# A change to a kernel

A Trainium2 kernel in raw Bass. Each change is traced through the code before it is run; then its result is given, and at the end why.

## The inputs

From the reference program:

~~~python
kernel_name = 'mk_macaron_d1_jaxref_r4_912a2f'
_drawn_inputs = setup_inputs
def setup_inputs(seed: int=0):
    np.random.seed(seed)
    _w = jnp.asarray
    def _L0_attn_setup():
        import jax, jax.numpy as jnp
        import numpy as np
        D_MODEL = 256
        B, S = (4, 512)
        key = jax.random.key(seed)
        k1, k2, k3 = jax.random.split(key, 3)
        scale = 1.0 / np.sqrt(D_MODEL)
        x = jax.random.normal(k1, (B, S, D_MODEL), dtype=jnp.float32)
        Wq = jax.random.normal(k2, (D_MODEL, D_MODEL), dtype=jnp.float32) * scale
        bq = jnp.zeros((D_MODEL,), dtype=jnp.float32)
        Wk = jax.random.normal(k3, (D_MODEL, D_MODEL), dtype=jnp.float32) * scale
        bk = jnp.zeros((D_MODEL,), dtype=jnp.float32)
        return {'x': x, 'Wq': Wq, 'bq': bq, 'Wk': Wk, 'bk': bk}
    _L0_attn_in = _L0_attn_setup()
    def _L0_ffn_setup():
        import jax, jax.numpy as jnp
        import numpy as np
        BLOCK = 16
        _GRID = jnp.array([0.0, 0.5, 1.0, 1.5, 2.0, 3.0, 4.0, 6.0], dtype=jnp.float32)
        _MID = jnp.array([0.25, 0.75, 1.25, 1.75, 2.5, 3.5, 5.0], dtype=jnp.float32)
        def fp4_quant_dequant(x):
            shape = x.shape
            xb = x.reshape(shape[:-1] + (shape[-1] // BLOCK, BLOCK))
            scale = jnp.max(jnp.abs(xb), axis=-1, keepdims=True) / 6.0
            scale = jnp.maximum(scale, jnp.float32(1e-12))
            xn = xb / scale
            idx = jnp.searchsorted(_MID, jnp.abs(xn))
            q = _GRID[idx] * jnp.sign(xn) * scale
            return q.reshape(shape)
        def fp4_linear(x, w):
            xq = fp4_quant_dequant(x)
            wq = fp4_quant_dequant(w)
            return jnp.einsum('bsk,nk->bsn', xq, wq)
        key = jax.random.key(seed)
        k1, k2, k3, k4 = jax.random.split(key, 4)
        H, I = (256, 704)
        x = jax.random.normal(k1, (4, 1024, H), dtype=jnp.float32)
        w_gate = jax.random.normal(k2, (I, H), dtype=jnp.float32) * 0.02
        w_up = jax.random.normal(k3, (I, H), dtype=jnp.float32) * 0.02
        w_down = jax.random.normal(k4, (H, I), dtype=jnp.float32) * 0.02
        return {'x': x, 'w_gate': w_gate, 'w_up': w_up, 'w_down': w_down}
    _L0_ffn_in = _L0_ffn_setup()
    _d = {'L0_attn_x': _L0_attn_in['x'], 'L0_attn_Wq': _L0_attn_in['Wq'], 'L0_attn_bq': _L0_attn_in['bq'], 'L0_attn_Wk': _L0_attn_in['Wk'], 'L0_attn_bk': _L0_attn_in['bk'], 'L0_ffn_w_gate': _L0_ffn_in['w_gate'], 'L0_ffn_w_up': _L0_ffn_in['w_up'], 'L0_ffn_w_down': _L0_ffn_in['w_down']}
    _x0 = _d['L0_attn_x']
    _d['L0_attn_x'] = jax.random.normal(jax.random.fold_in(jax.random.key(seed), 1), (32, 512, 256), dtype=_x0.dtype)
    del _x0
    return _d
def setup_inputs(seed=0):
    import zlib
    import numpy as np
    out = dict(_drawn_inputs(seed))
    spreads = {'L0_attn_bq': (0.0, 0.8), 'L0_attn_bk': (0.0, 0.8)}
    factors = {'L0_ffn_w_gate': 2.695}
    for name, (base, spread) in spreads.items():
        noise = np.random.default_rng([zlib.crc32(name.encode()), seed]).standard_normal(out[name].shape)
        drawn = base * np.exp(spread * noise) if base else spread * noise
        out[name] = jnp.asarray(drawn.astype(out[name].dtype))
    for name, factor in factors.items():
        out[name] = (out[name] * factor).astype(out[name].dtype)
    return out
~~~

## The kernel

This version passes the check below. Parts that the changes do not touch are left out, as marked.

~~~python
from contextlib import ExitStack
import numpy as np
import concourse.bass as bass
from concourse import mybir
F32, F16, BF16, I32 = mybir.dt.float32, mybir.dt.float16, mybir.dt.bfloat16, mybir.dt.int32
ALU = mybir.AluOpType
ACT = mybir.ActivationFunctionType
AX = mybir.AxisListType
P = 128
SEQS, TOKENS, D, FF = 32, 512, 256, 704
FP4_BLOCK = 16
TILES = TOKENS // P
QPS = TILES // 2
DC = D // P
FULL, REST = FF // P, FF % P
HC = 2 * FF // P
FWRAP = FF + P - REST
FB = FF // FP4_BLOCK
XB = TILES * D // FP4_BLOCK
GU = 2 * FF
GU_CUTS = [0, 512, 1024, GU]
EPS = 1e-5
SMALL = 1e-12
TINY = 1e-20
LIFT = 2.0 ** 22
ROUND_MIN = 1.5 * LIFT
EXPONENT, HALF_BIT = 0x7F800000, 0x00400000
SX = 2.0 ** 11
SW = 2.0 ** 12
SH = 2.0 ** 11
SM = 2.0 ** 14
SQ = 2.0 ** 7
SP = 2.0 ** 14
SLOTS = 8
FIRST_IT, LAST_IT = -1, SEQS + 2
LOOP_FROM, LOOP_TO = 3, SEQS - 1
PAIRS = (LOOP_TO - LOOP_FROM) // 2
A_TURNS = (("q0", "afront", 3), ("q1", "afront", 3))
OUT_TURNS = (("att0", "query", 4), ("down0", "duo", 3), ("down1", "duo", 3), ("att1", "query", 4))
AGES = 8
class Slot:
    def __init__(self):
        self.tile = [None] * AGES
        self.duo = [None] * AGES
        self.query = [None] * AGES
        self.front = [None] * AGES
        self.afront = [None] * AGES
def schedule():
    slots = []
    count = dict(tile=0, duo=0, query=0, front=0, afront=0)
    info = {"tile": [], "front": []}
    def start(s, what):
        s.started[what] = count[what]
        count[what] += 1
    for it in range(FIRST_IT, LAST_IT + 1):
        for j in range(SLOTS):
            s = Slot()
            s.it, s.j, s.started = it, j, {}
            if j < TILES and 0 <= it < SEQS:
                start(s, "tile")
                info["tile"].append((1, it, j))
            if j >= TILES and 0 <= it - 2 < SEQS:
                start(s, "tile")
                info["tile"].append((2, it - 2, j - TILES))
            if "tile" in s.started and j % 2 == 1:
                start(s, "duo")
            if j in (0, 2) and 0 <= it - 1 < SEQS:
                start(s, "query")
            if j == 0 and 0 <= it - 2 < SEQS:
                start(s, "front")
                info["front"].append((2, it - 2))
            if j == TILES and 0 <= it + 1 < SEQS:
                start(s, "front")
                info["front"].append((1, it + 1))
            if j == 6 and 0 <= it < SEQS:
                start(s, "afront")
            slots.append(s)
    for i, s in enumerate(slots):
        for k in range(min(AGES, i + 1)):
            past = slots[i - k].started
            s.tile[k], s.query[k], s.duo[k] = past.get("tile"), past.get("query"), past.get("duo")
            s.front[k], s.afront[k] = past.get("front"), past.get("afront")
    for order in (A_TURNS, OUT_TURNS):
        turn = 0
        for name, _, _ in order:
            info[name] = {}
        for s in slots:
            items = dict(tile=s.tile, duo=s.duo, query=s.query, front=s.front, afront=s.afront)
            for name, what, age in order:
                if items[what][age] is not None:
                    info[name][items[what][age]] = turn
                    turn += 1
    return slots, info
class Signal:
    def __init__(self, sem, per_pair):
        self.sem, self.per_pair = sem, per_pair
    def at(self, count, pair):
        return count if pair is None else pair * self.per_pair + count
def walk(engine, slots, emit):
    for s in slots:
        if s.it < LOOP_FROM:
            emit(s, None)
    with engine.Fori(0, PAIRS) as pair:
        for s in slots:
            if LOOP_FROM <= s.it < LOOP_FROM + 2:
                emit(s, pair)
    for s in slots:
        if s.it >= LOOP_TO:
            emit(s, None)
def macaron_kernel(nc, x_in, wq_in, bq_in, wk_in, bk_in, wg_in, wu_in, wd_in, out):
    slots, info = schedule()
    turn_q0, turn_q1, turn_att0, turn_att1 = (info[k] for k in ("q0", "q1", "att0", "att1"))
    turn_down = {2 * m + e: turn for e, k in enumerate(("down0", "down1")) for m, turn in info[k].items()}
    TPP, DPP, QPP, FPP, SPP = 2 * SLOTS, SLOTS, 2 * QPS, 4, 2
    TURNS_A = 2 * SPP
    x_view = x_in.rearrange("s (t p) d -> s p t d", p=P)
    out_view = out.rearrange("s (t p) d -> s p t d", p=P)
    ctx = ExitStack()
    with ctx:
        def sb(name, shape, dt=F32):
            return ctx.enter_context(nc.sbuf_tensor(name, shape, dt))
        def pb(name, shape, dt=F32):
            return ctx.enter_context(nc.psum_tensor(name, shape, dt))
        def sig(name, per_pair=0):
            return Signal(ctx.enter_context(nc.semaphore(name)), per_pair)
        x0 = sb("x0", [P, 2, TILES, D])
        x_later = sb("x_later", [P, 3, 2, TILES, D])
        x1, x2, x3 = (x_later[:, i, :, :, :] for i in range(3))
# ... lines 129 to 133 left out
        MC = DC * D + 2 * DC
        C_COL, V_COL = DC * D, DC * D + DC
# ... lines 136 to 138 left out
        c_col = sb("c_col", [P, DC])
        beta = sb("beta", [P, 1])
        beta16 = sb("beta16", [P, 1])
        gu_unit = sb("gu_unit", [P, 1])
        down_unit = sb("down_unit", [P, 1])
        score_unit = sb("score_unit", [P, 1])
        rho_unit = sb("rho_unit", [P, 1])
        ident = sb("ident", [P, P])
        ident16 = sb("ident16", [P, P], F16)
        own_sp = sb("own_sp", [P, P], F16)
        other_sp = sb("other_sp", [P, P], F16)
        minus_half = sb("minus_half", [P, TILES])
        f_scrap1, f_scrap2, a_scrap1, a_scrap2 = (sb(n, [P, TILES, D], F16)
                                                  for n in ("f_scrap1", "f_scrap2", "a_scrap1", "a_scrap2"))
        f_sum = sb("f_sum", [P, TILES])
        f_ss = sb("f_ss", [P, TILES])
        f_ve = sb("f_ve", [P, TILES])
        f_nm = sb("f_nm", [P, TILES])
        f_rstd = sb("f_rstd", [P, TILES])
# ... lines 158 to 170 left out
        NG = 12
        WCOLS = NG * D + DC * FWRAP
# ... lines 173 to 186 left out
        h_sl = sb("h_sl", [P, 2, 2 * FB, 2], F16)
        h_dq = sb("h_dq", [P, 2, 2, 2 * FF], F16)
        hT = sb("hT", [P, 4, HC, P], F16)
        a_sum = sb("a_sum", [P, TILES])
        a_ss = sb("a_ss", [P, TILES])
        a_ve = sb("a_ve", [P, TILES])
        a_nm = sb("a_nm", [P, TILES])
        a_rstd = sb("a_rstd", [P, TILES])
        a_shift = sb("a_shift", [P, TILES])
        a_xs = sb("a_xs", [P, TILES, D])
        xs_hi = sb("xs_hi", [P, TILES, D], F16)
        xs_lo = sb("xs_lo", [P, TILES, D], F16)
        aT = sb("aT", [P, 2, TILES, DC, P], F16)
        qT = sb("qT", [P, DC, TOKENS])
        qT_hi = sb("qT_hi", [P, DC, TOKENS], F16)
        qT_lo = sb("qT_lo", [P, DC, TOKENS], F16)
        rho = sb("rho", [P, TILES])
        s_nmax = sb("s_nmax", [P, 2])
        s_mneg = sb("s_mneg", [P, 2])
        s_bias = sb("s_bias", [P, 2])
        s_sum = sb("s_sum", [P, 2])
        s_rsum = sb("s_rsum", [P, 2])
        s_scale = sb("s_scale", [P, 2])
        p16 = sb("p16", [P, 2, 2, TOKENS], F16)
        pT = sb("pT", [P, 2, 2, TILES, P], F16)
        w_raw = sb("w_raw", [P, WCOLS])
        w_y = x_later[:, :, :, :, :].rearrange("p i a t d -> p (i a t d)")[:, 0:WCOLS]
        w_am = sb("w_am", [P, WCOLS // FP4_BLOCK])
        w_s = sb("w_s", [P, WCOLS // FP4_BLOCK])
        w_rs = sb("w_rs", [P, WCOLS // FP4_BLOCK])
        w_max = sb("w_max", [P, 4])
        w_gmax = sb("w_gmax", [P, 4])
        w_safe = sb("w_safe", [P, 4])
        w_inv = sb("w_inv", [P, 4])
        w_scale = sb("w_scale", [P, 4])
        wqk = qT[:, :, :].rearrange("p m (c d) -> p m c d", c=DC)
        bqk = sb("bqk", [P, 2, DC])
        gu_ps = pb("gu_ps", [P, 3 * 512])
        tr_a = pb("tr_a", [P, 512])
        sc_ps = pb("sc_ps", [P, 2, 512])
        out_ps = pb("out_ps", [P, 2, 512])
# ... lines 228 to 232 left out
        a_full = sig("a_full", TURNS_A)
        a_free = sig("a_free", TURNS_A)
# ... lines 235 to 241 left out
        out_full = sig("out_full", TPP + 2 * QPP)
# ... lines 243 to 249 left out
        xs_hi_done = sig("xs_hi_done", 2)
# ... lines 251 to 284 left out
        f_rstd_done = sig("f_rstd_done", FPP)
        f_shift_done = sig("f_shift_done", FPP)
        f_xn_done = sig("f_xn_done", FPP * TILES)
        f_xq_done = sig("f_xq_done", FPP)
        f_dh_done = sig("f_dh_done", FPP)
        f_dl_done = sig("f_dl_done", FPP)
        a_rstd_done = sig("a_rstd_done", 2)
        a_shift_done = sig("a_shift_done", 2)
        a_xs_done = sig("a_xs_done", 2 * TILES)
        xs_lo_done = sig("xs_lo_done", 2)
        pool_passed = sig("pool_passed")
        sp_passed = sig("sp_passed")
        w_in = [sig(f"w_in{i}") for i in range(3)]
        w_zero = sig("w_zero")
        consts = sig("consts")
        ident_done = sig("ident_done")
        w_am_done = sig("w_am_done")
        w_s_done = sig("w_s_done")
        w_rs_done = sig("w_rs_done")
# ... lines 304 to 321 left out
        UNITS = [(0, 4 * D), (4 * D, 4 * D), (8 * D, 4 * D), (NG * D, FWRAP), (NG * D + FWRAP, FWRAP)]
        GATE_UP_UNITS = 3
        W_BANKS = 3
        POOL_FRONT = {1: (0, 1, 2), 4: (3,)}
        DVE_FRONT = {1: (0,), 4: (1, 2, 3)}
        ACT_FRONT = {7: (1, 2, 3)}
# ... lines 328 to 334 left out
        GU_TURNS = len(w_turns)
# ... lines 336 to 341 left out
        W_LO = sum(to is not None for _, _, _, to in w_turns)
        def w_bank(u, cols, to=None):
            ap = (sc_ps[:, 0, :], sc_ps[:, 1, :], out_ps[:, 0, :])[u % W_BANKS][:, 0:sum(r for _, r in cols)]
            return ap if to is None or len(to.shape) == 2 else ap.rearrange("p (c o) -> p c o", o=P)
# ... lines 346 to 348 left out
        def blocks(ap, n):
            return ap.rearrange("p (b k) -> p b k", k=FP4_BLOCK)
        def per_block(ap, n):
            return ap.unsqueeze(2).broadcast_to([P, n, FP4_BLOCK])
        def twice(ap, n):
            return ap.unsqueeze(2).broadcast_to([P, n, 2])
        def pairs(ap):
            return ap.rearrange("p (b k e) -> p b k e", k=FP4_BLOCK // 2, e=2)
        def per_pair(ap, n):
            return ap.unsqueeze(2).broadcast_to([P, n, FP4_BLOCK // 2, 2])
        def duo_pairs(ap):
            return ap.rearrange("p i (b k e) -> p i b k e", k=FP4_BLOCK // 2, e=2)
        def duo_q(ap):
            return ap.rearrange("p (i b k e) -> p i b k e", i=2, k=FP4_BLOCK // 2, e=2)
        def duo_scale(ap):
            return ap.rearrange("p (i b) e -> p i b e", i=2).unsqueeze(3).broadcast_to([P, 2, FB, FP4_BLOCK // 2, 2])
        def out_bank(turn):
            return out_ps[:, turn % 2, 0:D]
# ... lines 367 to 398 left out
            def turn_probs(a, i, pair):
                sp.wait_ge(p_lo_done.sem, p_lo_done.at(2 * a + i + 1, pair))
                sp.sem_inc(sp_passed.sem, 1)
                if pair is not None or a >= 1:
                    sp.wait_ge(out_full.sem, out_full.at((turn_att0, turn_att1)[i][a - 1] + 1, pair))
                    sp.sem_inc(sp_passed.sem, 1)
                sp.dma_start_transpose(pT[:, i, :, :, :].rearrange("p h t k -> p (h t) k"),
                                       p16[:, i, :, :].rearrange("p h d -> p (h d)")).then_inc(pT_in[i].sem, 16)
            def emit(s, pair):
                if s.j == 0 and 1 <= s.it + 1 < SEQS:
                    b = s.it + 1
                    if b >= 2:
                        last = [n for n, (ffn, seq, t) in enumerate(info["tile"]) if (ffn, seq, t) == (1, b - 2, TILES - 1)][0]
                        sp.wait_ge(out_added.sem, out_added.at(turn_down[last] + 1, pair))
                    at = b if pair is None else pair * 2 + b
                    sp.dma_start(x0[:, b % 2, :, :], x_view[at] if pair is None else
                                 x_view[bass.ds(at, 1)].rearrange("s p t d -> (s p) t d")).then_inc(x_loaded[b % 2].sem, 16)
                if s.j == 3 and 0 <= s.it - 3 < SEQS:
                    b = s.it - 3
                    last = [n for n, (ffn, seq, t) in enumerate(info["tile"]) if (ffn, seq, t) == (2, b, TILES - 1)][0]
                    sp.wait_ge(out_added.sem, out_added.at(turn_down[last] + 1, pair))
                    at = b if pair is None else pair * 2 + b
                    sp.dma_start(out_view[at] if pair is None else
                                 out_view[bass.ds(at, 1)].rearrange("s p t d -> (s p) t d"),
                                 x3[:, b % 2, :, :]).then_inc(stored[b % 2].sem, 16)
                if s.front[2] is not None:
                    f = s.front[2]
                    sp.wait_ge(f_dl_done.sem, f_dl_done.at(f + 1, pair))
                    sp.sem_inc(sp_passed.sem, 1)
                    if pair is not None or f >= 2:
                        sp.wait_ge(gu_full.sem, gu_full.at(3 * TILES * (f - 1), pair))
                        sp.sem_inc(sp_passed.sem, 1)
                    sp.dma_start_transpose(xT[:, f % 2, :, :, :, :].rearrange("p h t c k -> p (h t c) k"),
                                           f_dq[:, :, :].rearrange("p h d -> p (h d)")).then_inc(xT_in[f % 2].sem, 16)
                if s.query[3] is not None:
                    turn_probs(s.query[3], 0, pair)
                if s.afront[2] is not None:
                    turn_tokens(s.afront[2], 0, pair)
                if s.duo[1] is not None:
                    m = s.duo[1]
                    sp.wait_ge(dl_done.sem, dl_done.at(m + 1, pair))
                    sp.sem_inc(sp_passed.sem, 1)
                    if pair is not None or m >= 2:
                        sp.wait_ge(out_full.sem, out_full.at(turn_down[2 * m - 4] + 1, pair))
                        sp.sem_inc(sp_passed.sem, 1)
                    sp.dma_start_transpose(hT[:, 2 * (m % 2) + 0, :, :],
                                           h_dq[:, m % 2, 0, :]).then_inc(hT_in[2 * (m % 2) + 0].sem, 16)
                if s.duo[1] is not None:
                    m = s.duo[1]
                    sp.wait_ge(dl_done.sem, dl_done.at(m + 1, pair))
                    sp.sem_inc(sp_passed.sem, 1)
                    if pair is not None or m >= 2:
                        sp.wait_ge(out_full.sem, out_full.at(turn_down[2 * m - 3] + 1, pair))
                        sp.sem_inc(sp_passed.sem, 1)
                    sp.dma_start_transpose(hT[:, 2 * (m % 2) + 1, :, :],
                                           h_dq[:, m % 2, 1, :]).then_inc(hT_in[2 * (m % 2) + 1].sem, 16)
                if s.afront[2] is not None:
                    turn_tokens(s.afront[2], 1, pair)
                if s.query[3] is not None:
                    turn_probs(s.query[3], 1, pair)
# ... lines 459 to 462 left out
        def _(pool):
            g = nc.gpsimd
            def emit(s, pair):
                if s.afront[3] is not None:
                    b = s.afront[3]
                    pool.wait_ge(xs_hi_done.sem, xs_hi_done.at(b + 1, pair))
                    if pair is not None or b >= 1:
                        pool.wait_ge(aT_in.sem, aT_in.at(32 * b, pair))
                    g.tensor_tensor(xs_lo[:, :, :], a_xs[:, :, :], xs_hi[:, :, :], ALU.subtract).then_inc(xs_lo_done.sem, 1)
                if s.front[3] is not None:
                    f = s.front[3]
                    pool.wait_ge(f_rs_done.sem, f_rs_done.at(f + 1, pair))
                    if pair is not None or f >= 1:
                        pool.wait_ge(f_t_done.sem, f_t_done.at(f, pair))
                    g.tensor_tensor(blocks(f_xq[:, :], XB), blocks(f_xn[:, :], XB),
                                    per_block(f_rs[:, :], XB), ALU.mult).then_inc(f_xq_done.sem, 1)
                if s.afront[2] is not None:
                    b = s.afront[2]
                    pool.wait_ge(a_ss_done.sem, a_ss_done.at(TILES * (b + 1), pair))
                    pool.sem_inc(pool_passed.sem, 1)
                    g.tensor_scalar(a_ve[:, :], a_ss[:, :], SX ** -2 / D, EPS * SX ** -2, ALU.mult, ALU.add).then_inc(a_ve_done.sem, 1)
                    pool.wait_ge(a_ve_done.sem, a_ve_done.at(b + 1, pair))
                    if pair is not None or b >= 1:
                        pool.wait_ge(a_xs_done.sem, a_xs_done.at(TILES * b, pair))
                    g.tensor_tensor(a_rstd[:, :], a_ve[:, :], minus_half[:, :], ALU.pow).then_inc(a_rstd_done.sem, 1)
                    pool.wait_ge(a_rstd_done.sem, a_rstd_done.at(b + 1, pair))
                    pool.wait_ge(a_nm_done.sem, a_nm_done.at(2 * b + 2, pair))
                    if pair is not None or b >= 1:
                        pool.wait_ge(a_xs_done.sem, a_xs_done.at(TILES * b, pair))
                    g.tensor_tensor(a_shift[:, :], a_nm[:, :], a_rstd[:, :], ALU.mult).then_inc(a_shift_done.sem, 1)
                if s.duo[2] is not None:
                    m = s.duo[2]
                    pool.wait_ge(rs_done.sem, rs_done.at(m + 1, pair))
                    g.tensor_tensor(blocks(hid2[:, m % 2, :], 2 * FB), blocks(hid2[:, m % 2, :], 2 * FB),
                                    per_block(h_rs[:, m % 2, 0:2 * FB], 2 * FB), ALU.mult).then_inc(xq_done.sem, 1)
                if s.front[1] is not None:
                    f = s.front[1]
                    pool.wait_ge(f_ss_done.sem, f_ss_done.at(TILES * (f + 1), pair))
                    pool.sem_inc(pool_passed.sem, 1)
                    g.tensor_scalar(f_ve[:, :], f_ss[:, :], 1.0 / D, EPS, ALU.mult, ALU.add).then_inc(f_ve_done.sem, 1)
                    pool.wait_ge(f_ve_done.sem, f_ve_done.at(f + 1, pair))
                    if pair is not None or f >= 1:
                        pool.wait_ge(f_xn_done.sem, f_xn_done.at(TILES * f, pair))
                    g.tensor_tensor(f_rstd[:, :], f_ve[:, :], minus_half[:, :], ALU.pow).then_inc(f_rstd_done.sem, 1)
                    pool.wait_ge(f_rstd_done.sem, f_rstd_done.at(f + 1, pair))
                    pool.wait_ge(f_nm_done.sem, f_nm_done.at(2 * f + 2, pair))
                    g.tensor_tensor(f_shift[:, :], f_nm[:, :], f_rstd[:, :], ALU.mult).then_inc(f_shift_done.sem, 1)
            for m in range(2):
                g.memset(w_raw[:, (m * 6 + 5) * D:(m * 6 + 6) * D], 0.0)
            g.memset(w_max[:, 3:4], 0.0).then_inc(w_zero.sem, 1)
            g.memset(minus_half[:, :], -0.5)
            g.memset(ident[:, :], 0.0).then_inc(consts.sem, 1)
            pool.wait_ge(consts.sem, 1)
            g.affine_select(out=ident[:, :], in_=ident[:, :], compare_op=ALU.not_equal, fill=1.0,
                            base=0, pattern=[[-1, P]], channel_multiplier=1).then_inc(ident_done.sem, 1)
            pool.wait_ge(ident_done.sem, 1)
            g.tensor_copy(ident16[:, :], ident[:, :]).then_inc(ident_done.sem, 1)
            g.tensor_scalar(own_sp[:, :], ident[:, :], SP, -2.0 * SP / TOKENS, ALU.mult, ALU.add).then_inc(ident_done.sem, 1)
            g.memset(other_sp[:, :], -2.0 * SP / TOKENS).then_inc(ident_done.sem, 1)
            for u, (at, n) in enumerate(UNITS):
                b = n // FP4_BLOCK
                blk = slice(at // FP4_BLOCK, at // FP4_BLOCK + b)
                pool.wait_ge(w_rs_done.sem, u + 1)
                g.tensor_tensor(blocks(w_t[:, at:at + n], b), blocks(w_raw[:, at:at + n], b),
                                per_block(w_rs[:, blk], b), ALU.mult).then_inc(w_xq_done.sem, 1)
            pool.wait_ge(w_max_done.sem, 3)
            g.partition_all_reduce(w_gmax[:, :], w_max[:, :], P, bass.bass_isa.ReduceOp.max).then_inc(w_gmax_done.sem, 1)
            for u, (at, n) in enumerate(UNITS):
                b = n // FP4_BLOCK
                blk = slice(at // FP4_BLOCK, at // FP4_BLOCK + b)
                pool.wait_ge(w_q_done.sem, u + 1)
                g.tensor_tensor(blocks(w_raw[:, at:at + n], b), blocks(w_t[:, at:at + n], b),
                                per_block(w_s[:, blk], b), ALU.mult).then_inc(w_dq_done.sem, 1)
                for k in POOL_FRONT.get(u, ()):
                    emit(first_front[k], None)
            emit(first_slot, None)
            walk(pool, rest, emit)
        @block.scalar
        def _(act):
            a_ = nc.scalar
            def emit(s, pair):
                if s.afront[1] is not None:
                    b = s.afront[1]
                    last = [n for n, x in enumerate(info["tile"]) if x == (1, b, 1)][0]
                    act.wait_ge(out_added.sem, out_added.at(turn_down[last] + 1, pair))
                    if pair is not None or b >= 1:
                        act.wait_ge(a_nm_done.sem, a_nm_done.at(2 * b - 1, pair))
                    for t in (0, 1):
                        a_.activation(a_scrap1[:, t, :], x1[:, b % 2, t, :], ACT.Copy, accum_out=a_sum[:, t:t + 1]).then_inc(a_sum_done.sem, 1)
                    act.wait_ge(a_sum_done.sem, a_sum_done.at(TILES * b + 2, pair))
                    if pair is not None or b >= 1:
                        act.wait_ge(a_shift_done.sem, a_shift_done.at(b, pair))
                    a_.activation(a_nm[:, 0:2], a_sum[:, 0:2], ACT.Copy, scale=-1.0 / D).then_inc(a_nm_done.sem, 1)
                if s.afront[1] is not None:
                    b = s.afront[1]
# ... lines 558 to 561 left out
                    for t in (2, 3):
                        a_.activation(a_scrap1[:, t, :], x1[:, b % 2, t, :], ACT.Copy, accum_out=a_sum[:, t:t + 1]).then_inc(a_sum_done.sem, 1)
                    act.wait_ge(a_sum_done.sem, a_sum_done.at(TILES * b + 4, pair))
                    if pair is not None or b >= 1:
                        act.wait_ge(a_shift_done.sem, a_shift_done.at(b, pair))
                    a_.activation(a_nm[:, 2:4], a_sum[:, 2:4], ACT.Copy, scale=-1.0 / D).then_inc(a_nm_done.sem, 1)
                if s.front[0] is not None:
                    f = s.front[0]
# ... lines 570 to 573 left out
                    else:
                        act.wait_ge(out_added.sem, out_added.at(turn_att1[QPS * seq + 0] + 1, pair))
                    if pair is not None or f >= 1:
                        act.wait_ge(f_nm_done.sem, f_nm_done.at(2 * f - 1, pair))
                    for t in (0, 1):
                        a_.activation(f_scrap1[:, t, :], src[:, seq % 2, t, :], ACT.Copy, accum_out=f_sum[:, t:t + 1]).then_inc(f_sum_done.sem, 1)
                    act.wait_ge(f_sum_done.sem, f_sum_done.at(TILES * f + 2, pair))
                    if pair is not None or f >= 1:
                        act.wait_ge(f_shift_done.sem, f_shift_done.at(f, pair))
                    a_.activation(f_nm[:, 0:2], f_sum[:, 0:2], ACT.Copy, scale=-1.0 / D).then_inc(f_nm_done.sem, 1)
                if s.front[0] is not None:
                    f = s.front[0]
# ... lines 586 to 589 left out
                    else:
                        act.wait_ge(out_added.sem, out_added.at(turn_att1[QPS * seq + 1] + 1, pair))
                    if pair is not None or f >= 1:
                        act.wait_ge(f_nm_done.sem, f_nm_done.at(2 * f - 0, pair))
                    for t in (2, 3):
                        a_.activation(f_scrap1[:, t, :], src[:, seq % 2, t, :], ACT.Copy, accum_out=f_sum[:, t:t + 1]).then_inc(f_sum_done.sem, 1)
                    act.wait_ge(f_sum_done.sem, f_sum_done.at(TILES * f + 4, pair))
                    if pair is not None or f >= 1:
                        act.wait_ge(f_shift_done.sem, f_shift_done.at(f, pair))
                    a_.activation(f_nm[:, 2:4], f_sum[:, 2:4], ACT.Copy, scale=-1.0 / D).then_inc(f_nm_done.sem, 1)
                if s.afront[2] is not None:
                    b = s.afront[2]
                    act.wait_ge(a_shift_done.sem, a_shift_done.at(b + 1, pair))
                    if pair is not None or b >= 1:
                        act.wait_ge(xs_lo_done.sem, xs_lo_done.at(b, pair))
                    for t in (0, 1):
                        a_.activation(a_xs[:, t, :], x1[:, b % 2, t, :], ACT.Identity, scale=a_rstd[:, t:t + 1],
                                      bias=a_shift[:, t:t + 1]).then_inc(a_xs_done.sem, 1)
                    for t in (2, 3):
                        a_.activation(a_xs[:, t, :], x1[:, b % 2, t, :], ACT.Identity, scale=a_rstd[:, t:t + 1],
                                      bias=a_shift[:, t:t + 1]).then_inc(a_xs_done.sem, 1)
                    act.wait_ge(a_xs_done.sem, a_xs_done.at(TILES * (b + 1), pair))
                    if pair is not None or b >= 1:
                        act.wait_ge(out_full.sem, out_full.at(turn_att1[QPS * b - 1] + 1, pair))
                        act.wait_ge(aT_in.sem, aT_in.at(32 * b, pair))
                    a_.activation(xs_hi[:, :, :], a_xs[:, :, :], ACT.Copy).then_inc(xs_hi_done.sem, 1)
                if s.afront[3] is not None:
                    b = s.afront[3]
                    act.wait_ge(a_full.sem, a_full.at(turn_q0[b] + 1, pair))
                    if pair is not None or b >= 1:
                        act.wait_ge(ql_done.sem, ql_done.at(DC * (b - 1) + 1, pair))
                    a_.activation(qT[:, 0, :], tr_a[:, :], ACT.Identity, scale=SQ / (SX * SM),
                                  bias=c_col[:, 0:1]).then_inc(a_free.sem, 1)
                    act.wait_ge(a_free.sem, a_free.at(turn_q0[b] + 1, pair))
                    a_.activation(qT_hi[:, 0, :], qT[:, 0, :], ACT.Copy).then_inc(q_hi_done.sem, 1)
                if s.query[3] is not None:
                    a = s.query[3]
# ... lines 627 to 646 left out
                if s.tile[0] is not None:
                    n = s.tile[0]
                    act.wait_ge(gu_full.sem, gu_full.at(3 * n + 2, pair))
                    if pair is not None or n >= 2:
                        act.wait_ge(hid_done.sem, hid_done.at(n - 1, pair))
                    a_.activation(sg[:, n % 2, :], gu_ps[:, 0:FF], ACT.Silu, scale=gu_unit[:, :]).then_inc(silu_done.sem, 1)
                if s.afront[3] is not None:
                    b = s.afront[3]
# ... lines 655 to 760 left out
            def w_hi(u):
                _, cols, to, _ = w_turns[u]
                scale = w_scale[:, 0:1] if len(to.shape) == 2 else w_scale[:, 1:2]
                return a_.activation(to, w_bank(u, cols, to), ACT.Copy, scale=scale)
            act.wait_ge(w_scale_done.sem, 3)
            a_.activation(m_hi[:, :], mall[:, :], ACT.Copy, scale=w_scale[:, 2:3]).then_inc(m_hi_done.sem, 1)
            emit(first_front[0], None)
            for u in range(GU_TURNS):
# ... lines 769 to 778 left out
        def _(dve):
            v = nc.vector
            AND, OR = ALU.bitwise_and, ALU.bitwise_or
            def exponents(out_, in_):
                return v.tensor_scalar(out_.bitcast(I32), in_.bitcast(I32), EXPONENT, HALF_BIT, AND, OR)
            def emit(s, pair):
# ... lines 785 to 791 left out
                    v.tensor_scalar(f_s[:, :], f_am[:, :], 1.0 / 6.0, SMALL, ALU.mult, ALU.max).then_inc(f_s_done.sem, 1)
                if s.query[2] is not None:
                    a = s.query[2]
                    dve.wait_ge(score_full.sem, score_full.at(2 * a + 2, pair))
                    v.tensor_reduce(s_nmax[:, :], sc_ps[:, :, :], AX.X, ALU.max, negate=True).then_inc(nmax_done.sem, 1)
                if s.query[4] is not None:
                    a = s.query[4]
                    seq, t = a // QPS, 2 * (a % QPS) + 0
                    dve.wait_ge(out_full.sem, out_full.at(turn_att0[a] + 1, pair))
                    v.scalar_tensor_tensor(out=x2[:, seq % 2, t, :], in0=out_bank(turn_att0[a]), scalar=1.0 / (SP * SX),
                                           in1=x1[:, seq % 2, t, :], op0=ALU.mult, op1=ALU.add).then_inc(out_added.sem, 1)
                if s.query[2] is not None:
                    a = s.query[2]
                    half = a % QPS
                    dve.wait_ge(nmax_done.sem, nmax_done.at(a + 1, pair))
                    dve.wait_ge(rho_done.sem, rho_done.at(a // QPS + 1, pair))
                    v.scalar_tensor_tensor(out=s_mneg[:, :], in0=s_nmax[:, :], scalar=score_unit[:, :], in1=rho[:, 2 * half:2 * half + 2],
                                           op0=ALU.mult, op1=ALU.subtract).then_inc(mneg_done.sem, 1)
                if s.query[2] is not None:
# ... lines 811 to 813 left out
                    if pair is not None or a >= 1:
                        dve.wait_ge(exp_done.sem, exp_done.at(2 * a, pair))
                    v.tensor_tensor(s_bias[:, :], s_mneg[:, :], rho[:, 2 * half:2 * half + 2], ALU.add).then_inc(bias_done.sem, 1)
                if s.front[2] is not None:
                    f = s.front[2]
                    dve.wait_ge(f_lifted.sem, f_lifted.at(f + 1, pair))
                    v.scalar_tensor_tensor(out=f_t[:, :], in0=f_y[:, :], scalar=ROUND_MIN, in1=f_xq[:, :],
                                           op0=ALU.max, op1=ALU.add).then_inc(f_t_done.sem, 1)
                if s.front[1] is not None:
                    f = s.front[1]
# ... lines 824 to 945 left out
                    a = s.query[2]
                    dve.wait_ge(exp_done.sem, exp_done.at(2 * a + 2, pair))
                    if pair is not None or a >= 1:
                        dve.wait_ge(scale_done.sem, scale_done.at(a, pair))
                    v.reciprocal(s_rsum[:, :], s_sum[:, :]).then_inc(rsum_done.sem, 1)
                if s.query[4] is not None:
                    a = s.query[4]
                    seq, t = a // QPS, 2 * (a % QPS) + 1
                    dve.wait_ge(out_full.sem, out_full.at(turn_att1[a] + 1, pair))
                    v.scalar_tensor_tensor(out=x2[:, seq % 2, t, :], in0=out_bank(turn_att1[a]), scalar=1.0 / (SP * SX),
                                           in1=x1[:, seq % 2, t, :], op0=ALU.mult, op1=ALU.add).then_inc(out_added.sem, 1)
            for u, (at, n) in enumerate(UNITS):
                blk = slice(at // FP4_BLOCK, (at + n) // FP4_BLOCK)
                b = n // FP4_BLOCK
                if u == 0:
                    dve.wait_ge(w_in[0].sem, 64)
                if u == GATE_UP_UNITS:
                    dve.wait_ge(w_in[1].sem, 32)
                v.tensor_reduce(w_am[:, blk], blocks(w_raw[:, at:at + n], b), AX.X, ALU.max,
# ... lines 965 to 967 left out
                dve.wait_ge(w_s_done.sem, u + 1)
                v.reciprocal(w_rs[:, blk], w_s[:, blk]).then_inc(w_rs_done.sem, 1)
            gb = NG * D // FP4_BLOCK
            v.tensor_reduce(w_max[:, 0:1], w_am[:, 0:gb], AX.X, ALU.max).then_inc(w_max_done.sem, 1)
# ... lines 972 to 974 left out
            def w_lo(u):
                _, cols, hi, to = w_turns[u]
                scale = w_scale[:, 0:1] if len(to.shape) == 2 else w_scale[:, 1:2]
                return v.scalar_tensor_tensor(out=to, in0=w_bank(u, cols, to), scalar=scale, in1=hi, op0=ALU.mult,
                                              op1=ALU.subtract)
            for u, (at, n) in enumerate(UNITS):
# ... lines 981 to 983 left out
                v.scalar_tensor_tensor(out=w_t[:, at:at + n], in0=w_y[:, at:at + n], scalar=ROUND_MIN,
                                       in1=w_t[:, at:at + n], op0=ALU.max, op1=ALU.add).then_inc(w_t_done.sem, 1)
                dve.wait_ge(w_t_done.sem, u + 1)
                v.scalar_tensor_tensor(out=w_t[:, at:at + n], in0=w_y[:, at:at + n], scalar=ROUND_MIN,
# ... lines 988 to 1020 left out
        def _(pe):
            t_ = nc.tensor
            def products(dst, terms, exact=()):
                ins = None
                todo = [(x, y) for xh, xl, yh, yl in terms for x, y in ((xh, yh), (xh, yl), (xl, yh))] + list(exact)
                for i, (x, y) in enumerate(todo):
                    ins = t_.matmul(dst, x, y, start=(i == 0), stop=(i == len(todo) - 1))
                return ins
            def gate_up(n, k):
                f, t, cut = n // TILES, n % TILES, slice(GU_CUTS[k], GU_CUTS[k + 1])
                return products(gu_ps[:, cut], [(xT[:, f % 2, 0, t, c, :], xT[:, f % 2, 1, t, c, :],
                                                 wgu_hi[:, c, cut], wgu_lo[:, c, cut]) for c in range(DC)])
            def attend(a, i, turn):
                t = 2 * (a % QPS) + i
                return products(out_bank(turn), [(pT[:, i, 0, k, :], pT[:, i, 1, k, :], xs_hi[:, k, :], xs_lo[:, k, :])
                                                 for k in range(TILES)],
                                [((own_sp if k == t else other_sp)[:, :], xs[:, k, :])
                                 for k in range(TILES) for xs in (xs_hi, xs_lo)])
            def scores(half, i):
                tok = slice((2 * half + i) * P, (2 * half + i + 1) * P)
                return products(sc_ps[:, i, :].rearrange("p (t k) -> p t k", k=P),
                                [(qT_hi[:, c, tok], qT_lo[:, c, tok], aT[:, 0, :, c, :], aT[:, 1, :, c, :]) for c in range(DC)])
            def project(to, c):
                return products(to[:, :].rearrange("p (t k) -> p t k", k=P), [(m_hi[:, e * D + c * P:e * D + (c + 1) * P],
                                            m_lo[:, e * D + c * P:e * D + (c + 1) * P],
                                            aT[:, 0, :, e, :], aT[:, 1, :, e, :]) for e in range(DC)])
            def down(n):
                h = hT[:, n % 4, :, :]
                terms = [(h[:, k, :], w[:, k, :]) for k in range(FULL) for w in (wd_hi, wd_lo)]
                terms += [(h[:, FULL, :], wd_hi[:, FULL, :]), (hT[0:REST, n % 4, FULL, :], wd_lo[0:REST, FULL, :])]
                terms += [(h[:, FULL + 1 + k, :], wd_late[:, k, :]) for k in range(FULL)]
                for i, (x, w) in enumerate(terms):
                    ins = t_.matmul(out_bank(turn_down[n]), x, w, start=(i == 0), stop=(i == len(terms) - 1))
                return ins
            def emit(s, pair):
                if s.tile[0] is not None:
                    n = s.tile[0]
                    if n % TILES == 0:
                        f = n // TILES
                        pe.wait_ge(xT_in[f % 2].sem, xT_in[f % 2].at(16 * (f // 2 + 1), pair))
                    if pair is not None or n >= 1:
                        pe.wait_ge(silu_done.sem, silu_done.at(n, pair))
                    gate_up(n, 0).then_inc(gu_full.sem, 1)
                    if pair is not None or n >= 1:
                        pe.wait_ge(hid_done.sem, hid_done.at(n, pair))
                    gate_up(n, 1).then_inc(gu_full.sem, 1)
                if s.afront[3] is not None:
                    b = s.afront[3]
                    pe.wait_ge(aT_in.sem, aT_in.at(32 * (b + 1), pair))
                    if pair is not None or turn_q0[b] >= 1:
                        pe.wait_ge(a_free.sem, a_free.at(turn_q0[b], pair))
                    project(tr_a, 0).then_inc(a_full.sem, 1)
                    if pair is not None or b >= 1:
                        pe.wait_ge(p_lo_done.sem, p_lo_done.at(2 * QPS * b - 1, pair))
                    for t in range(TILES):
                        ins = products(sc_ps[:, 0, t:t + 1],
# ... lines 1077 to 1079 left out
                if s.query[4] is not None:
                    a = s.query[4]
                    if a % QPS == 0:
                        pe.wait_ge(xs_lo_done.sem, xs_lo_done.at(a // QPS + 1, pair))
                    pe.wait_ge(pT_in[0].sem, pT_in[0].at(16 * (a + 1), pair))
                    if pair is not None or turn_att0[a] >= 2:
                        pe.wait_ge(out_added.sem, out_added.at(turn_att0[a] - 1, pair))
                    attend(a, 0, turn_att0[a]).then_inc(out_full.sem, 1)
                if s.tile[0] is not None:
                    n = s.tile[0]
# ... lines 1090 to 1107 left out
                if s.query[4] is not None:
                    a = s.query[4]
                    pe.wait_ge(pT_in[1].sem, pT_in[1].at(16 * (a + 1), pair))
                    if pair is not None or turn_att1[a] >= 2:
                        pe.wait_ge(out_added.sem, out_added.at(turn_att1[a] - 1, pair))
                    attend(a, 1, turn_att1[a]).then_inc(out_full.sem, 1)
                if s.query[1] is not None:
                    a = s.query[1]
# ... lines 1116 to 1133 left out
                    at = 512 + i * DC + c
                    for e in range(DC):
                        t_.matmul(gu_ps[:, at:at + 1], wqk[:, w, e, c * P:(c + 1) * P], bqk[:, b, e:e + 1],
                                  start=(e == 0), stop=(e == DC - 1))
            at = 512 + 2 * DC
            for e in range(DC):
                ins = t_.matmul(gu_ps[:, at:at + 1], bqk[:, 0, e:e + 1].broadcast_to([P, P]), bqk[:, 1, e:e + 1],
                                start=(e == 0), stop=(e == DC - 1))
            ins.then_inc(m_full.sem, 1)
            pe.wait_ge(ident_done.sem, 4)
            def w_turn(u):
                _, cols, _, _ = w_turns[u]
                bank, at = w_bank(u, cols), 0
                for c, rows in cols:
                    ins = t_.transpose(bank[:, at:at + rows], w_raw[0:rows, c:c + P], ident[0:rows, 0:rows])
                    at += rows
                return ins
            for u in range(GU_TURNS):
                pe.wait_ge(w_dq_done.sem, w_turns[u][0] + 1)
# ... lines 1153 to 1169 left out
_INS = ["L0_attn_x", "L0_attn_Wq", "L0_attn_bq", "L0_attn_Wk", "L0_attn_bk",
        "L0_ffn_w_gate", "L0_ffn_w_up", "L0_ffn_w_down"]
def kernel(**inputs):
# ... lines 1173 to 1176 left out
    for name in _INS:
        a = np.ascontiguousarray(inputs[name])
        arrays[f"in_{name}"] = a
        args.append(nc.dram_tensor(f"in_{name}", a.shape, mybir.dt.from_np(a.dtype), kind="ExternalInput").ap())
    out = nc.dram_tensor("out", (SEQS, TOKENS, D), F32, kind="ExternalOutput").ap()
# ... lines 1182 to 1185 left out
~~~

## The check

Each version is built for the chip and then run in the instruction-level simulator with its race detector on. The run must end, and the outputs must be finite and agree with the reference within bounds. A version can fail by a data race, a semaphore race, a deadlock, NaN or inf, wrong values, a read of memory that it has not written, or a refusal by the build. The simulator fills memory that was never written with NaN and refuses most reads of bytes that still belong to an earlier tile.

## Change 1, to the kernel above

~~~diff
--- before.py
+++ after.py
@@ -35,7 +35,7 @@
 FIRST_IT, LAST_IT = -1, SEQS + 2
 LOOP_FROM, LOOP_TO = 3, SEQS - 1
 PAIRS = (LOOP_TO - LOOP_FROM) // 2
-A_TURNS = (("q0", "afront", 3), ("q1", "afront", 3))
+A_TURNS = (("q0", "afront", 3), ("q1", "afront", 3), ("sum", "afront", 4))
 OUT_TURNS = (("att0", "query", 4), ("down0", "duo", 3), ("down1", "duo", 3), ("att1", "query", 4))
 AGES = 8
 class Slot:
@@ -109,10 +109,10 @@
             emit(s, None)
 def macaron_kernel(nc, x_in, wq_in, bq_in, wk_in, bk_in, wg_in, wu_in, wd_in, out):
     slots, info = schedule()
-    turn_q0, turn_q1, turn_att0, turn_att1 = (info[k] for k in ("q0", "q1", "att0", "att1"))
+    turn_q0, turn_q1, turn_sum, turn_att0, turn_att1 = (info[k] for k in ("q0", "q1", "sum", "att0", "att1"))
     turn_down = {2 * m + e: turn for e, k in enumerate(("down0", "down1")) for m, turn in info[k].items()}
     TPP, DPP, QPP, FPP, SPP = 2 * SLOTS, SLOTS, 2 * QPS, 4, 2
-    TURNS_A = 2 * SPP
+    TURNS_A = 3 * SPP
     x_view = x_in.rearrange("s (t p) d -> s p t d", p=P)
     out_view = out.rearrange("s (t p) d -> s p t d", p=P)
     ctx = ExitStack()
@@ -145,7 +145,6 @@
         rho_unit = sb("rho_unit", [P, 1])
         ident = sb("ident", [P, P])
         ident16 = sb("ident16", [P, P], F16)
-        own_sp = sb("own_sp", [P, P], F16)
         other_sp = sb("other_sp", [P, P], F16)
         minus_half = sb("minus_half", [P, TILES])
         f_scrap1, f_scrap2, a_scrap1, a_scrap2 = (sb(n, [P, TILES, D], F16)
@@ -193,7 +192,9 @@
         a_nm = sb("a_nm", [P, TILES])
         a_rstd = sb("a_rstd", [P, TILES])
         a_shift = sb("a_shift", [P, TILES])
+        a_own = sb("a_own", [P, 2 * TILES])
         a_xs = sb("a_xs", [P, TILES, D])
+        token_sum = sb("token_sum", [P, D])
         xs_hi = sb("xs_hi", [P, TILES, D], F16)
         xs_lo = sb("xs_lo", [P, TILES, D], F16)
         aT = sb("aT", [P, 2, TILES, DC, P], F16)
@@ -213,7 +214,7 @@
         w_y = x_later[:, :, :, :, :].rearrange("p i a t d -> p (i a t d)")[:, 0:WCOLS]
         w_am = sb("w_am", [P, WCOLS // FP4_BLOCK])
         w_s = sb("w_s", [P, WCOLS // FP4_BLOCK])
-        w_rs = sb("w_rs", [P, WCOLS // FP4_BLOCK])
+        w_rs = a_xs[:, :, :].rearrange("p t d -> p (t d)")[:, 0:WCOLS // FP4_BLOCK]
         w_max = sb("w_max", [P, 4])
         w_gmax = sb("w_gmax", [P, 4])
         w_safe = sb("w_safe", [P, 4])
@@ -291,6 +292,9 @@
         a_rstd_done = sig("a_rstd_done", 2)
         a_shift_done = sig("a_shift_done", 2)
         a_xs_done = sig("a_xs_done", 2 * TILES)
+        a_own_done = sig("a_own_done", 4)
+        x1_own_done = sig("x1_own_done", 2 * TILES)
+        x1_ready = sig("x1_ready", 2)
         xs_lo_done = sig("xs_lo_done", 2)
         pool_passed = sig("pool_passed")
         sp_passed = sig("sp_passed")
@@ -469,6 +473,12 @@
                     if pair is not None or b >= 1:
                         pool.wait_ge(aT_in.sem, aT_in.at(32 * b, pair))
                     g.tensor_tensor(xs_lo[:, :, :], a_xs[:, :, :], xs_hi[:, :, :], ALU.subtract).then_inc(xs_lo_done.sem, 1)
+                if s.afront[6] is not None:
+                    b = s.afront[6]
+                    pool.wait_ge(a_free.sem, a_free.at(turn_sum[b] + 1, pair))
+                    pool.wait_ge(x1_own_done.sem, x1_own_done.at(TILES * (b + 1), pair))
+                    g.tensor_tensor(x1[:, b % 2, :, :], x1[:, b % 2, :, :],
+                                    token_sum[:, :].unsqueeze(1).broadcast_to([P, TILES, D]), ALU.add).then_inc(x1_ready.sem, 1)
                 if s.front[3] is not None:
                     f = s.front[3]
                     pool.wait_ge(f_rs_done.sem, f_rs_done.at(f + 1, pair))
@@ -490,6 +500,14 @@
                     if pair is not None or b >= 1:
                         pool.wait_ge(a_xs_done.sem, a_xs_done.at(TILES * b, pair))
                     g.tensor_tensor(a_shift[:, :], a_nm[:, :], a_rstd[:, :], ALU.mult).then_inc(a_shift_done.sem, 1)
+                if s.afront[2] is not None:
+                    b = s.afront[2]
+                    pool.wait_ge(a_shift_done.sem, a_shift_done.at(b + 1, pair))
+                    if pair is not None or b >= 1:
+                        pool.wait_ge(x1_own_done.sem, x1_own_done.at(TILES * b, pair))
+                    pool.sem_inc(pool_passed.sem, 1)
+                    g.tensor_scalar(a_own[:, 0:TILES], a_rstd[:, :], 1.0 / SX, 1.0, ALU.mult, ALU.add).then_inc(a_own_done.sem, 1)
+                    g.tensor_scalar(a_own[:, TILES:2 * TILES], a_shift[:, :], 1.0 / SX, 0.0, ALU.mult, ALU.add).then_inc(a_own_done.sem, 1)
                 if s.duo[2] is not None:
                     m = s.duo[2]
                     pool.wait_ge(rs_done.sem, rs_done.at(m + 1, pair))
@@ -517,7 +535,6 @@
                             base=0, pattern=[[-1, P]], channel_multiplier=1).then_inc(ident_done.sem, 1)
             pool.wait_ge(ident_done.sem, 1)
             g.tensor_copy(ident16[:, :], ident[:, :]).then_inc(ident_done.sem, 1)
-            g.tensor_scalar(own_sp[:, :], ident[:, :], SP, -2.0 * SP / TOKENS, ALU.mult, ALU.add).then_inc(ident_done.sem, 1)
             g.memset(other_sp[:, :], -2.0 * SP / TOKENS).then_inc(ident_done.sem, 1)
             for u, (at, n) in enumerate(UNITS):
                 b = n // FP4_BLOCK
@@ -541,6 +558,12 @@
         def _(act):
             a_ = nc.scalar
             def emit(s, pair):
+                if s.afront[5] is not None:
+                    b = s.afront[5]
+                    act.wait_ge(a_full.sem, a_full.at(turn_sum[b] + 1, pair))
+                    if pair is not None or b >= 1:
+                        act.wait_ge(x1_ready.sem, x1_ready.at(b, pair))
+                    a_.activation(token_sum[:, :], tr_a[:, 0:D], ACT.Copy, scale=1.0 / (SP * SX)).then_inc(a_free.sem, 1)
                 if s.afront[1] is not None:
                     b = s.afront[1]
                     last = [n for n, x in enumerate(info["tile"]) if x == (1, b, 1)][0]
@@ -613,6 +636,20 @@
                         act.wait_ge(out_full.sem, out_full.at(turn_att1[QPS * b - 1] + 1, pair))
                         act.wait_ge(aT_in.sem, aT_in.at(32 * b, pair))
                     a_.activation(xs_hi[:, :, :], a_xs[:, :, :], ACT.Copy).then_inc(xs_hi_done.sem, 1)
+                if s.afront[2] is not None:
+                    b = s.afront[2]
+                    act.wait_ge(a_own_done.sem, a_own_done.at(2 * b + 2, pair))
+                    act.wait_ge(a_xs_done.sem, a_xs_done.at(TILES * b + 2, pair))
+                    for t in (0, 1):
+                        a_.activation(x1[:, b % 2, t, :], x1[:, b % 2, t, :], ACT.Identity, scale=a_own[:, t:t + 1],
+                                      bias=a_own[:, TILES + t:TILES + t + 1]).then_inc(x1_own_done.sem, 1)
+                if s.afront[2] is not None:
+                    b = s.afront[2]
+                    act.wait_ge(a_own_done.sem, a_own_done.at(2 * b + 2, pair))
+                    act.wait_ge(a_xs_done.sem, a_xs_done.at(TILES * b + 4, pair))
+                    for t in (2, 3):
+                        a_.activation(x1[:, b % 2, t, :], x1[:, b % 2, t, :], ACT.Identity, scale=a_own[:, t:t + 1],
+                                      bias=a_own[:, TILES + t:TILES + t + 1]).then_inc(x1_own_done.sem, 1)
                 if s.afront[3] is not None:
                     b = s.afront[3]
                     act.wait_ge(a_full.sem, a_full.at(turn_q0[b] + 1, pair))
@@ -798,6 +835,7 @@
                     a = s.query[4]
                     seq, t = a // QPS, 2 * (a % QPS) + 0
                     dve.wait_ge(out_full.sem, out_full.at(turn_att0[a] + 1, pair))
+                    dve.wait_ge(x1_ready.sem, x1_ready.at(seq + 1, pair))
                     v.scalar_tensor_tensor(out=x2[:, seq % 2, t, :], in0=out_bank(turn_att0[a]), scalar=1.0 / (SP * SX),
                                            in1=x1[:, seq % 2, t, :], op0=ALU.mult, op1=ALU.add).then_inc(out_added.sem, 1)
                 if s.query[2] is not None:
@@ -952,6 +990,7 @@
                     a = s.query[4]
                     seq, t = a // QPS, 2 * (a % QPS) + 1
                     dve.wait_ge(out_full.sem, out_full.at(turn_att1[a] + 1, pair))
+                    dve.wait_ge(x1_ready.sem, x1_ready.at(seq + 1, pair))
                     v.scalar_tensor_tensor(out=x2[:, seq % 2, t, :], in0=out_bank(turn_att1[a]), scalar=1.0 / (SP * SX),
                                            in1=x1[:, seq % 2, t, :], op0=ALU.mult, op1=ALU.add).then_inc(out_added.sem, 1)
             for u, (at, n) in enumerate(UNITS):
@@ -1031,11 +1070,10 @@
                 return products(gu_ps[:, cut], [(xT[:, f % 2, 0, t, c, :], xT[:, f % 2, 1, t, c, :],
                                                  wgu_hi[:, c, cut], wgu_lo[:, c, cut]) for c in range(DC)])
             def attend(a, i, turn):
-                t = 2 * (a % QPS) + i
                 return products(out_bank(turn), [(pT[:, i, 0, k, :], pT[:, i, 1, k, :], xs_hi[:, k, :], xs_lo[:, k, :])
-                                                 for k in range(TILES)],
-                                [((own_sp if k == t else other_sp)[:, :], xs[:, k, :])
-                                 for k in range(TILES) for xs in (xs_hi, xs_lo)])
+                                                 for k in range(TILES)])
+            def add_tokens():
+                return products(tr_a[:, 0:D], [], [(other_sp[:, :], xs[:, k, :]) for k in range(TILES) for xs in (xs_hi, xs_lo)])
             def scores(half, i):
                 tok = slice((2 * half + i) * P, (2 * half + i + 1) * P)
                 return products(sc_ps[:, i, :].rearrange("p (t k) -> p t k", k=P),
@@ -1053,6 +1091,13 @@
                     ins = t_.matmul(out_bank(turn_down[n]), x, w, start=(i == 0), stop=(i == len(terms) - 1))
                 return ins
             def emit(s, pair):
+                if s.afront[4] is not None:
+                    b = s.afront[4]
+                    pe.wait_ge(xs_hi_done.sem, xs_hi_done.at(b + 1, pair))
+                    pe.wait_ge(xs_lo_done.sem, xs_lo_done.at(b + 1, pair))
+                    if pair is not None or turn_sum[b] >= 1:
+                        pe.wait_ge(a_free.sem, a_free.at(turn_sum[b], pair))
+                    add_tokens().then_inc(a_full.sem, 1)
                 if s.tile[0] is not None:
                     n = s.tile[0]
                     if n % TILES == 0:
@@ -1140,7 +1185,7 @@
                 ins = t_.matmul(gu_ps[:, at:at + 1], bqk[:, 0, e:e + 1].broadcast_to([P, P]), bqk[:, 1, e:e + 1],
                                 start=(e == 0), stop=(e == DC - 1))
             ins.then_inc(m_full.sem, 1)
-            pe.wait_ge(ident_done.sem, 4)
+            pe.wait_ge(ident_done.sem, 3)
             def w_turn(u):
                 _, cols, _, _ = w_turns[u]
                 bank, at = w_bank(u, cols), 0
~~~

### Trace

1. Hunks in order.
- `A_TURNS` gains `("sum", "afront", 4)`; `turn_sum` is unpacked; `TURNS_A` goes from 4 to 6, which alters `a_full`, `a_free` and PSUM bank `tr_a`.
- `own_sp` goes; `a_own` [P,8] and `token_sum` [P,256] arrive; `w_rs` becomes a view of `a_xs`.
- Signals `a_own_done` (4 per pair), `x1_own_done` (8), `x1_ready` (2).
- Pool: `afront[6]` adds `token_sum` into `x1`; `afront[2]` writes `a_own`; the `own_sp` write and its increment go.
- ACT: `afront[5]` evacuates `tr_a` into `token_sum`; `afront[2]` rewrites `x1` in place.
- DVE: both `x2` updates also wait `x1_ready`.
- PE: `attend` drops the exact terms; `add_tokens` runs at `afront[4]`; the `ident_done` wait goes from 4 to 3.

2. Does the arithmetic still agree? Before, `own_sp` = SP·I − 2SP/512 on the own tile and `other_sp` = −2SP/512 elsewhere, scaled by 1/(SP·SX): xs/SX − (2/512)·Σxs/SX. Now `a_rstd` comes from `SX ** -2 / D` and power −0.5, so it is SX times the true rstd. `a_own` is 1 + a_rstd/SX, with bias a_shift/SX, so x1 becomes x1 + xs/SX. `add_tokens` multiplies `other_sp` with every `xs_hi` and `xs_lo` tile, and ACT scales by `1.0 / (SP * SX)`. `other_sp` is constant, so every output row holds the same token sum, and one [P,256] tile serves all four tiles. The algebra matches.

3. Turn numbers. `afront` b starts at it=b, j=6. Age 3 is it=b+1, j=1; age 4 is j=2; age 5 is j=3; age 6 is j=4. All are below AGES=8. Turns: q0[b]=3b, q1[b]=3b+1, sum[b]=3b+2. Two sequences per pair make 6, equal to `TURNS_A`. For b=0 PE waits `a_free` at 2, runs, and ACT brings it to 3; q0 of b=1 has turn 3 and waits `a_free` at 3. For b=31 the work falls at it=32, inside LAST_IT=34. In the loop, count plus 6·pair is the same arithmetic. The q1 release is in lines left out, but the names come from `info`, so they renumber themselves.

4. Is `tr_a` safe as a bank? PE writes `tr_a[:, 0:D]`, 256 fp32 columns within one bank, with `start=(i == 0)` over 8 matmuls; `todo` is just `exact` when `terms` is empty. ACT reads after `a_full.at(turn_sum[b] + 1)`; the next PE write waits `a_free`. Each group ends before the next starts, so no two accumulation groups are open together in this bank.

5. Operands of `add_tokens`: `xs_hi_done` and `xs_lo_done` at b+1 are waited. Could ACT overwrite `xs_hi` for b+1 too early? That write waits `out_full` of the last att1 of sequence b, a matmul group issued after `add_tokens` on PE. The Trainium skill (TensorE) says matmuls start and complete in program order, so the wait covers `add_tokens`. `xs_lo` of b+1 waits `xs_hi_done` at b+2, after that. Closed.

6. Who reads old `x1` when ACT rewrites it? Readers are the sums, the sums of squares, and the `a_xs` activations. `a_own` follows `a_shift_done`, which follows `a_rstd`, which follows `a_ss_done` at 4(b+1) and `a_nm_done` at 2b+2; so the statistics are complete, on whichever engine. ACT waits `a_xs_done` at 4b+2 and 4b+4 before the matching tiles. Writing in place with identical patterns raises no overlap shift. The write of `x1` by the down stage was awaited through `out_added` at `afront[1]` for the first half; the second half's wait is left out.

7. Then Pool. It waits `x1_own_done` at 4(b+1) and `a_free` at 3b+3, reads `x1` and `token_sum`, writes `x1`. All operands are fp32 SBUF, [P,4,256], the second with step 0 on the middle dimension: no PSUM is touched. DVE waits `x1_ready` at seq+1 in both x2 updates. With b=0: ACT 4 increments, Pool 1, DVE waits 1. With b=1: 8, 2, 2. When `x1[:, b % 2]` is overwritten for b+2, the writer on DVE has already passed `x1_ready` at b+1, which follows the ACT and Pool accesses.

8. Reuse of the small buffers. `token_sum`: ACT waits `x1_ready` at b before overwriting. `a_own`: Pool waits `x1_own_done` at 4b. Could Pool overwrite `a_rstd` or `a_shift` for b+1 while `a_own` of b still reads them? Pool at it=b+1, j=4 waits `x1_own_done` at 4(b+1), which ACT can raise only after `a_own_done` at 2b+2. The next `a_rstd` write is at it=b+2, j=0, later in Pool's program. Ordered by a semaphore, not only by the queue. The two `a_own` instructions write disjoint halves, and ACT waits for both.

9. Could the new waits form a cycle? PE j=2 needs Pool j=1 (`xs_lo`), ACT j=0 (`xs_hi`) and ACT j=1 (`a_free`). ACT j=3 needs PE j=2 and the earlier sequence's Pool. Pool j=4 needs ACT j=0 and j=3. DVE's first query[4] for b is at it=b+1, j=4, needing Pool j=4, where `afront[6]` is the only Pool work shown. The `afront[2]` order on ACT is `a_xs`, `xs_hi`, then `a_own_done`; Pool's `a_own` at j=0 needs only `a_shift` and the previous `x1_own_done`. Every new edge points to an earlier slot, or to work at the head of the same slot. Closed for printed lines; `emit` is partly left out.

10. The alias `w_rs`. WCOLS = 12·256 + 2·768 = 4608, so 288 floats of the 1024 in `a_xs`. `a_xs` is declared before it and both are F32. DVE writes it by reciprocal, Pool reads it under `w_rs_done` in the first unit loop only; the second loop uses `w_s`. The first `a_xs` write is ACT at it=1, j=0 after `a_shift_done` at 1. Pool reaches that `a_shift` only after `w_q_done` at 5, whose rounding consumes the `w_t` Pool produced from `w_rs`. The lines tying `w_q` to `w_xq_done` are left out, but the data chain needs that link. No live overlap appears.

11. `ident_done`: affine_select 1, ident16 2, `other_sp` 3. PE waits 3, so `other_sp` is written before any use. A wait for 4 in an omitted line would hang; none is printed. No printed use of `own_sp` remains, and `attend` no longer needs `t`.

12. Space: `own_sp` 256 and `w_rs` 1152 bytes leave, 1056 bytes arrive, so SBUF does not grow. ACT's scale and bias are [P,1] SBUF slices, as its other activations take them.

13. Weighing: the riskiest new access is Pool's in-place `x1` update between ACT's rewrite and DVE's read; `x1_own_done.at(TILES * (b + 1), pair)` and `x1_ready.at(seq + 1, pair)` close it. The alias of `w_rs` and omitted waits leave a small residue. No fault follows from the printed lines, so the forecast is a pass.

Verdict before the run: it passes the check (chance of passing: 87 in 100).

### Result

The version passed the check.

## Why change 1 passed

A near version failed with a data race:

~~~text
PsumBankConflict: PSUM bank conflict (core 0): Activation READ(out_ps) and the earlier PE WRITE(out_ps) both use PSUM bank 6, partitions 0-31, and nothing orders them: the earlier instruction is PE instruction #945 and engine Activation is only synchronized with PE instructions through #922.
Prior Instruction I-5523 :  PE Matmult out=[dt.float32@out_ps_set:[[1024, 128], [1, 256]]] in=[dt.float16@wd_late_set+1024:[[1280, 128], [1, 256]], dt.float16@hT_set+4096:[[5632, 128], [1, 128]]] start_tensor_calc=False stop_tensor_calc=True tile_size=(128, 128) tile_position=(0, 0)  update:S[out_full]++1
[cut]
~~~

From that version to this one (the hunks that bear on the fault; 2 others are left out):

~~~diff
--- before.py
+++ after.py
@@ -36,5 +36,5 @@
 LOOP_FROM, LOOP_TO = 3, SEQS - 1
 PAIRS = (LOOP_TO - LOOP_FROM) // 2
-A_TURNS = (("q0", "afront", 3), ("q1", "afront", 3))
+A_TURNS = (("q0", "afront", 3), ("q1", "afront", 3), ("sum", "afront", 4))
 OUT_TURNS = (("att0", "query", 4), ("down0", "duo", 3), ("down1", "duo", 3), ("att1", "query", 4))
 AGES = 8
@@ -110,8 +110,8 @@
 def macaron_kernel(nc, x_in, wq_in, bq_in, wk_in, bk_in, wg_in, wu_in, wd_in, out):
     slots, info = schedule()
-    turn_q0, turn_q1, turn_att0, turn_att1 = (info[k] for k in ("q0", "q1", "att0", "att1"))
+    turn_q0, turn_q1, turn_sum, turn_att0, turn_att1 = (info[k] for k in ("q0", "q1", "sum", "att0", "att1"))
     turn_down = {2 * m + e: turn for e, k in enumerate(("down0", "down1")) for m, turn in info[k].items()}
     TPP, DPP, QPP, FPP, SPP = 2 * SLOTS, SLOTS, 2 * QPS, 4, 2
-    TURNS_A = 2 * SPP
+    TURNS_A = 3 * SPP
     x_view = x_in.rearrange("s (t p) d -> s p t d", p=P)
     out_view = out.rearrange("s (t p) d -> s p t d", p=P)
@@ -563,8 +561,8 @@
                 if s.afront[5] is not None:
                     b = s.afront[5]
-                    act.wait_ge(sum_full.sem, sum_full.at(b + 1, pair))
+                    act.wait_ge(a_full.sem, a_full.at(turn_sum[b] + 1, pair))
                     if pair is not None or b >= 1:
                         act.wait_ge(x1_ready.sem, x1_ready.at(b, pair))
-                    a_.activation(token_sum[:, :], out_ps[:, 0, D:2 * D], ACT.Copy, scale=1.0 / (SP * SX)).then_inc(sum_done.sem, 1)
+                    a_.activation(token_sum[:, :], tr_a[:, 0:D], ACT.Copy, scale=1.0 / (SP * SX)).then_inc(a_free.sem, 1)
                 if s.afront[1] is not None:
                     b = s.afront[1]
@@ -1076,5 +1074,5 @@
                                                  for k in range(TILES)])
             def add_tokens():
-                return products(out_ps[:, 0, D:2 * D], [], [(other_sp[:, :], xs[:, k, :]) for k in range(TILES) for xs in (xs_hi, xs_lo)])
+                return products(tr_a[:, 0:D], [], [(other_sp[:, :], xs[:, k, :]) for k in range(TILES) for xs in (xs_hi, xs_lo)])
             def scores(half, i):
                 tok = slice((2 * half + i) * P, (2 * half + i + 1) * P)
@@ -1098,7 +1096,7 @@
                     pe.wait_ge(xs_hi_done.sem, xs_hi_done.at(b + 1, pair))
                     pe.wait_ge(xs_lo_done.sem, xs_lo_done.at(b + 1, pair))
-                    if pair is not None or b >= 1:
-                        pe.wait_ge(sum_done.sem, sum_done.at(b, pair))
-                    add_tokens().then_inc(sum_full.sem, 1)
+                    if pair is not None or turn_sum[b] >= 1:
+                        pe.wait_ge(a_free.sem, a_free.at(turn_sum[b], pair))
+                    add_tokens().then_inc(a_full.sem, 1)
                 if s.tile[0] is not None:
                     n = s.tile[0]
~~~

The likeliest break was the PSUM bank for the token sum. `add_tokens` writes `tr_a[:, 0:D]` and ACT copies it out. `tr_a` is fp32 [P, 512], one 2 KiB bank. The sum is a third turn, `("sum", "afront", 4)`, numbered 3b+2: PE waits `a_free` at `turn_sum[b]`, ACT waits `a_full` at `turn_sum[b] + 1`, and the copy itself raises `a_free`. The next printed `tr_a` write, q0 of b+1, waits for 3b+3, so PE cannot enter the bank during ACT's read.

The near version put the sum in `out_ps[:, 0, D:2 * D]`. `out_bank` uses columns 0:D of the same bank on even turns. Its `sum_full`/`sum_done` pair ordered only the sum's own accesses. The waits of a down group are left out; by the message nothing orders its write with ACT's copy. The message names ACT's read and a PE write at offset 0 of `out_ps`, 256 columns, with operand `wd_late_set` and `stop_tensor_calc=True`: the last matmul of a down group. ACT is synchronized only through PE #922, which cannot be before the end of `add_tokens`, and not to #945.

The rule comes from the message and the PSUM skill page: accesses by two engines must be ordered per bank and 32-partition quadrant, so disjoint columns do not help.

The trace in hindsight. The forecast was right. Step 4 decided it, with step 3's turn numbers: the sum has the `tr_a` bank by turn, and every printed access is chained through `a_full` and `a_free`. Step 13 named Pool's `x1` update as riskiest, while the near version broke on the PSUM bank; the closure in step 4 still covers that. Steps 3, 4 and 9 lean on left-out q1 lines, step 6 on a left-out half of the statistics waits, step 7 on the unprinted writer of `x1`, and step 10 on unprinted `w_q` links and `first_front`. The pass settles, for the simulator, the doubts over those lines, the `w_rs` alias and the `ident_done` count. A chip run of this version is not run.

To carry over. When a new matmul result is placed in spare columns of a PSUM bank, check that the new write and its read are each ordered against every other engine's accesses to that bank in the same quadrants, not only to those columns; giving the result a numbered turn in the bank's own full/free semaphores does so.
